# A change to a kernel

A Trainium2 kernel in raw Bass. Each change is traced through the code before it is run; then its result is given, and at the end why.

## The inputs

From the reference program:

~~~python
kernel_name = 'mk_metaformer_d1_conv_nchw128_r2_2fcd9e'
~~~

The reference program's inputs, by name, type and shape:

~~~text
x: float32 [4, 64, 32, 32]
L0_conv_offset_w: float32 [18, 64, 3, 3]
L0_conv_offset_b: float32 [18]
L0_conv_mask_w: float32 [9, 64, 3, 3]
L0_conv_mask_b: float32 [9]
L0_conv_weight: float32 [64, 64, 3, 3]
L0_conv_bn_gamma: float32 [64]
L0_conv_bn_beta: float32 [64]
L0_conv_bn_mean: float32 [64]
L0_conv_bn_var: float32 [64]
L0_ffn_sigma: float32 [16]
L0_ffn_phi: float32 [2048, 16]
L0_ffn_M_u: float32 [4, 3, 64, 64]
L0_ffn_M_phi_plus: float32 [4, 16, 64, 64]
L0_ffn_M_phi_minus: float32 [4, 16, 64, 64]
L0_ffn_log_weights: float32 [4]
L0_ffn_gumbel: float32 [4]
~~~

## The kernel

This version passes the check below. Parts that the changes do not touch are left out, as marked.

~~~python
import numpy as np
import concourse.bass as bass
from concourse import mybir
from contextlib import ExitStack
F32, F16, I32 = mybir.dt.float32, mybir.dt.float16, mybir.dt.int32
ALU, ACT, AX = mybir.AluOpType, mybir.ActivationFunctionType, mybir.AxisListType
P = 128
B, C, H, W = 4, 64, 32, 32
T = H * W
BP = B // 2
NJ = T // (2 * P)
NQ = BP * NJ
NR = 2 * NQ
BLK = 4
TAPS = 9
NOFF = 3 * TAPS
NCH = 32
ROW = 4 * C
SIDE = H + 1
PH, PW = H + 2, W + 2
K = 16
HALF = T // 2
BRANCHES = 4
HLEN = HALF + 2
HPAD = P + 2
HROW = HPAD + HALF + 2
START = 2
LN1_EPS, LN2_EPS, BN_EPS = 1e-6, 1e-5, 1e-5
U_SCALE = 32.0
PHI_SCALE = 256.0
SEGS = [(0, HALF // 8), (HALF // 8, HALF // 4), (HALF // 4, HALF // 2), (HALF // 2, HALF)]
RSQRT_SEED = float(0x5F3759DF)
TAP_HALVES = (range(0, 5), range(5, 9))
NCOL = P + 1
WARM_UP = 9
HOSTED_AT = ((3, 4, 5, 10), (11, 12, 13, 15))
def metaformer_kernel(nc, x, offset_w, offset_b, mask_w, mask_b, weight, gamma, beta, mean, var,
                      sigma, phi, m_u, m_plus, m_minus, log_weights, gumbel, ident_in, grid_in, first_row_in, out):
    ctx = ExitStack()
    with ctx:
        def sb(name, shape, dt=F32):
            return ctx.enter_context(nc.sbuf_tensor(name, shape, dt))
        def sem(name):
            return ctx.enter_context(nc.semaphore(name))
        def dram(name, shape, dt=F32):
            return nc.dram_tensor(name, shape, dt, kind="Internal").ap()
        def ap(a, offset, dims):
            return bass.AP(a.tensor, offset, dims)
        padded = dram("padded", [B, PH, PW, C])
        table = [dram(f"corner_table{i}", [2 * SIDE * SIDE, ROW]) for i in range(BP)]
        hankel = dram("filter_rows", [K, 4, HROW], F16)
        ident_swap = sb("ident_swap", [P, 3, P])
        ident, swap = ident_swap[:, 0, :], ident_swap[:, 1, :]
        fold = ident_swap[:, 2, 0:C]
        grid = sb("grid", [P, 8, NOFF])
        first_row = sb("first_row", [P, BLK])
        zeros = sb("zeros", [P, PW * C // 16])
        ones = sb("ones", [K, P])
        off_bias = sb("off_bias", [P, NOFF])
        w_off = sb("w_off", [P, TAPS, NCH])
        w_scaled = sb("w_scaled", [C, TAPS * C])
        w_main = sb("w_main", [P, 5, C])
        bn_col = sb("bn_col", [C, 2])
        bn_row = sb("bn_row", [P, 4, C])
        x_tok = sb("x_tok", [P, NQ, 2, 2, C])
        stat = sb("stat", [P, 6, 16])
        offs = sb("offs", [P, NQ, BLK, NOFF])
        mask = sb("mask", [P, NQ, BLK, TAPS])
        pos = sb("pos", [P, BLK, TAPS, 2])
        pos_i = sb("pos_i", [P, BLK, TAPS, 2], I32)
        corner = sb("corner", [P, BLK, TAPS, 2])
        frac = sb("frac", [P, BLK, TAPS, 2])
# ... lines 73 to 76 left out
        G = sb("G", [P, BLK, TAPS, ROW])
        V = sb("V", [P, 2, TAPS * C])
# ... lines 79 to 84 left out
        st2 = sb("st2", [P, 6, 2])
        u_tok = sb("u_tok", [P, 2 * C])
        u_hi = sb("u_hi", [P, NQ, 2, 2, C], F16)
        u_lo = sb("u_lo", [P, NQ, 2, 2, C], F16)
# ... lines 89 to 94 left out
        mu_raw = sb("mu_raw", [C, BRANCHES, 3 * C])
        mu = sb("mu", [P, 4, 3, C])
        u_conv = sb("u_conv", [P, 2, 2, 2, P])
        o_sb = sb("o_sb", [P, 2, 2 * P])
# ... lines 99 to 103 left out
        m_raw = filt[:, late:late + 4096].rearrange("d (r m k e) -> d r m (k e)", r=BRANCHES, m=2, k=8)
        n_pad_flat = filt[:, late + 4096:late + 4096 + BP * PH * PW]
        n_pad = n_pad_flat.rearrange("c (b y x) -> c b y x", b=BP, y=PH)
        off_ch = filt[:, late + 6408:late + 7432].rearrange("n (b s) -> n b s", b=2)
        w_raw = filt[0:C, late + 7432:late + 8008]
        x_ch = mixw_flat[:, 0:BP * T].rearrange("c (b t) -> c b t", b=BP)
        x_rev = mixw_flat[:, BP * T:2 * BP * T].rearrange("c (b t) -> c b t", b=BP)
        w_off_dup = mixw_flat[0:NOFF, 4096:5248].rearrange("o (t h c) -> o t h c", t=TAPS, h=2)
        w_off_raw = mixw_flat[0:NOFF, 5248:5824]
        f_rows = mixw_flat[0:K, 5824:5824 + 2 * HROW].bitcast(F16).rearrange("k (p h c) -> k p h c", p=2, h=2)
        phi_sb = mixw_flat[:, 7112:7240].rearrange("s (j p k) -> s j p k", j=NJ, p=2)
        n_uT = sb("n_uT", [P, 2 * BP * (1 + HALF)])
        n_tok = n_uT[:, 0:NQ * 4 * C].rearrange("s (q b p c) -> s q b p c", q=NQ, b=2, p=2)
        uT = n_uT[:].rearrange("c (p b a) -> c p b a", p=2, b=BP)
        bank = [ctx.enter_context(nc.psum_tensor(f"bank{i}", [P, 512], F32)) for i in range(8)]
        conv_ps, acc_ps = bank[0:2], bank[2:4]
# ... lines 120 to 122 left out
        wts = bank[7][:, 0:2 * BLK * TAPS * 4].rearrange("s (z k t n) -> s z k t n", z=2, k=BLK, t=TAPS)
        tok_ps = [a[:, 256:256 + P] for a in acc_ps]
        y_ps, y_chan_ps = tail_ps[:, 256:256 + 2 * C], tail_ps[:, 384:384 + P]
        s_x = [sem(f"s_x{i}") for i in range(BP)]
        s_ident, s_const, s_woff, s_w, s_bn, s_phi, s_mats, s_small = (
            sem(n) for n in ("s_ident", "s_const", "s_woff", "s_w", "s_bn", "s_phi", "s_mats", "s_small"))
        ones_ready = sem("ones_ready")
        zeroed, border_stored, padded_stored = sem("zeroed"), sem("border_stored"), [sem(f"padded_stored{i}") for i in range(BP)]
        table_stored = [sem(f"table_stored{i}") for i in range(BP)]
        x_reversed = sem("x_reversed")
        x_turned, x_copied, n_ready, n_turned, n_copied = (
# ... lines 134 to 145 left out
        v_ready = [sem(f"v_ready{i}") for i in range(2)]
        val_copied, y_done, y_exp, y_used, u_ready = (
            sem(n) for n in ("val_copied", "y_done", "y_exp", "y_used", "u_ready"))
        val_turned, y_convolved, y_copied = sem("val_turned"), sem("y_convolved"), sem("y_copied")
        u_turned, u_copied = sem("u_turned"), sem("u_copied")
        filt_loaded = [sem(f"filt_loaded{k}") for k in range(K)]
        conv_done = [sem(f"conv_done{i}") for i in range(2)]
# ... lines 153 to 157 left out
        N_SMALL = 3
        N_MATS = 5 * BRANCHES
        block = ctx.enter_context(nc.Block())
        def load_matrices(engine, i, m):
            for r in range(BRANCHES):
                for kh in range(2):
                    engine.dma_start(m_raw[C * kh:C * kh + C, r, i, :].rearrange("d (k e) -> d k e", k=8),
                                     ap(m, (r * K + 8 * kh) * C * C, [[C, C], [C * C, 8], [1, C]])).then_inc(s_mats, 16)
        @block.sync
        def _(sp):
            sp.dma_start(ident_swap[:], ident_in).then_inc(s_ident, 16)
            for bp in range(BP):
                sp.dma_start(x_ch[:, bp, :], ap(x, bp * 2 * C * T, [[T, P], [1, T]])).then_inc(s_x[bp], 16)
            sp.dma_start(w_off_raw[0:2 * TAPS, :], ap(offset_w, 0, [[C * TAPS, 2 * TAPS], [1, C * TAPS]])).then_inc(s_woff, 16)
            sp.dma_start(w_off_raw[2 * TAPS:NOFF, :], ap(mask_w, 0, [[C * TAPS, TAPS], [1, C * TAPS]])).then_inc(s_woff, 16)
            sp.dma_start(grid[:], grid_in).then_inc(s_const, 16)
            sp.dma_start(first_row[:], first_row_in).then_inc(s_const, 16)
            sp.dma_start(off_bias[:, 0:2 * TAPS], ap(offset_b, 0, [[0, P], [1, 2 * TAPS]])).then_inc(s_const, 16)
            sp.dma_start(off_bias[:, 2 * TAPS:NOFF], ap(mask_b, 0, [[0, P], [1, TAPS]])).then_inc(s_const, 16)
            sp.dma_start(phi_sb, ap(phi, 0, [[2 * K, P], [2 * P * K, NJ], [1, 2 * K]]).rearrange("s j (p k) -> s j p k", p=2)
                         ).then_inc(s_phi, 16)
            sp.wait_ge(zeroed, 1)
            edge = PW * C
            for b in range(B):
                for r in (0, PH - 1):
                    sp.dma_start(ap(padded, (b * PH + r) * edge, [[edge // 16, 16], [1, edge // 16]]),
                                 zeros[0:16, :]).then_inc(border_stored, 16)
            for col in (0, PW - 1):
                sp.dma_start(ap(padded, edge + col * C, [[PH * edge, B], [edge, H], [1, C]]),
                             zeros[:, 0:C]).then_inc(border_stored, 16)
            load_matrices(sp, 0, m_plus)
            sp.wait_ge(border_stored, 16 * (2 * B + 2))
            def store_table(bp):
                sp.wait_ge(n_ready, bp + 1)
                for j in range(NJ):
                    for b2 in range(2):
                        b = 2 * bp + b2
                        dst = ap(padded, ((b * PH + 1 + H - 8 * (j + 1)) * PW + 1) * C, [[edge, 8], [2 * C, 16], [1, 2 * C]])
                        sp.dma_start(dst, n_tok[:, 4 * bp + j, b2].rearrange("s p c -> s (p c)")).then_inc(padded_stored[bp], 16)
                sp.wait_ge(padded_stored[bp], 16 * 2 * NJ)
                for b2 in range(2):
                    for cy in range(2):
                        sp.dma_start(ap(table[bp], b2 * SIDE * SIDE * ROW + cy * 2 * C, [[SIDE * ROW, SIDE], [ROW, SIDE], [1, 2 * C]]),
                                     ap(padded, ((2 * bp + b2) * PH + cy) * edge, [[edge, SIDE], [C, SIDE], [1, 2 * C]])
                                     ).then_inc(table_stored[bp], 16)
            def load_filters(ks):
                for k in ks:
                    sp.dma_start(filt_h[:, k].rearrange("s p h c -> s (p h) c"),
                                 ap(hankel, k * 4 * HROW + HPAD - 2 - (P - 1), [[1, P], [HROW, 4], [1, HLEN]])
                                 ).then_inc(filt_loaded[k], 16)
            store_table(0)
            sp.wait_ge(f_rows_ready, 1)
            sp.dma_start(ap(hankel, 0, [[4 * HROW, K], [1, 4 * HROW]]), f_rows.rearrange("k p h c -> k (p h c)")
                         ).then_inc(f_rows_stored, 16)
            sp.wait_ge(f_rows_stored, 16)
            load_filters(range(8))
            store_table(1)
            sp.wait_ge(mats_summed, 4 * BRANCHES)
            sp.wait_ge(off_turned, BP)
            sp.wait_ge(w_ready, 2)
            load_filters(range(8, K))
        @block.gpsimd
        def _(pool):
            pool.memset(zeros[:], 0.0).then_inc(zeroed, 1)
            pool.memset(n_pad_flat, 0.0)
            pool.memset(w_off[:], 0.0).then_inc(zeroed, 1)
            for bp in range(BP):
                pool.wait_ge(table_stored[bp], 16 * 4)
                for q in range(4 * bp, 4 * bp + 4):
                    pool.wait_ge(idx_ready, q + 1)
                    for k in range(BLK):
                        pool.wait_ge(v_ready[k % 2], START + 2 * q + k // 2 - 1)
                        pool.sem_inc(pool_marks, 1)
                        for tap in range(TAPS):
                            pool.indirect_dma_start(
                                G[:, k, tap, :], None, table[bp],
                                bass.IndirectOffsetOnAxis(ap=idx[:, q % 2, k, tap:tap + 1], axis=0)
                            ).then_inc(gathered[k], 16)
        @block.vector
        def _(dve):
            steps = [0]
            def link(ins):
                steps[0] += 1
                ins.then_inc(dve_step, 1)
                dve.wait_ge(dve_step, steps[0])
            def rsqrt(y, v, t):
                link(dve.tensor_scalar(t.bitcast(I32), v.bitcast(I32), 1, None, ALU.logical_shift_right))
                link(dve.tensor_scalar(y.bitcast(I32), t.bitcast(I32), -1.0, RSQRT_SEED, ALU.mult, ALU.add))
                for _ in range(3):
                    link(dve.scalar_tensor_tensor(t, y, -0.5, y, ALU.mult, ALU.mult))
                    link(dve.tensor_tensor(t, t, v, ALU.mult))
                    link(dve.scalar_tensor_tensor(y, t, 1.5, y, ALU.add, ALU.mult))
            for s in (*v_ready, y_used):
                dve.sem_inc(s, START)
            dve.memset(ones[:], 1.0).then_inc(ones_ready, 1)
            dve.memset(f_rows, 0.0)
# ... lines 254 to 279 left out
            def offsets(bp):
                dve.wait_ge(off_turned, bp + 1)
                for b2 in range(2):
                    dst = offs[:, 4 * bp:4 * bp + 4, b2::2, :].rearrange("s (g j) p n -> s g (j p) n", g=2)
                    src = off_bank[bp][:, 256 * b2:256 * b2 + 256].rearrange("s (m g n) -> s g m n", m=4, g=2)
                    last = dve.tensor_tensor(dst, grid[:].rearrange("s (g m) n -> s g m n", g=2), src[:, :, :, 0:NOFF], ALU.subtract)
                last.then_inc(off_copied, 1)
                dve.wait_ge(off_copied, bp + 1)
            def masks(bp):
                m = mask[:, 4 * bp:4 * bp + 4].rearrange("s q k t -> s (q k t)")
                dve.wait_ge(mask_exp, bp + 1)
                link(dve.tensor_scalar(m, m, 1.0, None, ALU.add))
                link(dve.reciprocal(m, m))
# ... lines 293 to 314 left out
            def branch_logits():
                dve.wait_ge(s_small, 16 * N_SMALL)
                link(dve.tensor_tensor(br[:, 2, :], br[:, 0, :], br[:, 1, :], ALU.add))
                link(dve.tensor_reduce(br[:, 3, 0:1], br[:, 2, :], AX.X, ALU.max))
                dve.tensor_scalar(br[:, 4, :], br[:, 2, :], br[:, 3, 0:1], None, ALU.subtract).then_inc(br_ready, 1)
                for r in range(BRANCHES):
                    dve.memset(br[:, 8, r:r + 1], float(BRANCHES - r))
# ... lines 322 to 342 left out
            def spectrum_scales():
                rsqrt(sig[:, 1, :], sig[:, 0, :], sig[:, 2, :])
                link(dve.tensor_tensor(sig[:, 1, :], sig[:, 1, :], sig[:, 0, :], ALU.mult))
                rsqrt(sig[:, 3, :], sig[:, 1, :], sig[:, 2, :])
                link(dve.tensor_tensor(sig[:, 3, :], sig[:, 3, :], sig[:, 1, :], ALU.mult))
# ... lines 348 to 363 left out
            def filter_rows():
                dve.wait_ge(phi_turned, 1)
                for par in range(2):
                    last = dve.tensor_reduce(f_max[:, 2 + par:3 + par], val_ps[par][0:K, :], AX.X, ALU.max, apply_absolute_value=True)
                link(last)
                link(dve.tensor_tensor(f_max[:, 0:1], f_max[:, 2:3], f_max[:, 3:4], ALU.max))
                link(dve.tensor_scalar(f_max[:, 0:1], f_max[:, 0:1], 1e-30, 1.0 / PHI_SCALE, ALU.max, ALU.mult))
                link(dve.reciprocal(f_max[:, 1:2], f_max[:, 0:1]))
                for par in range(2):
                    row = f_rows[:, par, :, HPAD:HPAD + HALF]
                    link(dve.tensor_scalar(row[:, 0, :], val_ps[par][0:K, :], f_max[:, 1:2], None, ALU.mult))
                    last = dve.scalar_tensor_tensor(row[:, 1, :], val_ps[par][0:K, :], f_max[:, 1:2], row[:, 0, :], ALU.mult, ALU.subtract)
# ... lines 376 to 378 left out
            def weigh(q, p, b2):
                k = 2 * p + b2
                dve.wait_ge(gathered[k], 16 * TAPS * (q + 1))
                g = G[:, k].rearrange("s t (n c) -> s (t n) c", c=C)
                w = wts[:, q % 2, k].rearrange("s t n -> s (t n)").unsqueeze(2).broadcast_to([P, 4 * TAPS, C])
                link(dve.tensor_tensor(g, g, w, ALU.mult))
                link(dve.tensor_tensor(G[:, k, :, 0:2 * C], G[:, k, :, 0:2 * C], G[:, k, :, 2 * C:4 * C], ALU.add))
                if b2 == 0:
                    dve.wait_ge(val_turned, START + 2 * q + p)
                dve.tensor_tensor(V[:, b2].rearrange("s (t c) -> s t c", c=C), G[:, k, :, 0:C], G[:, k, :, C:2 * C], ALU.add
                                  ).then_inc(v_ready[b2], 1)
            def activate(q, p):
                r = 2 * q + p
                x2 = x_tok[:, q, p]
                dve.wait_ge(y_exp, r + 1)
                link(dve.tensor_scalar(expo[:], expo[:], 1.0, None, ALU.add))
                link(dve.reciprocal(sil[:], expo[:]))
                dve.tensor_tensor(sil[:], y_ps.rearrange("s (b c) -> s b c", b=2), sil[:], ALU.mult).then_inc(y_used, 1)
                dve.wait_ge(y_used, START + r + 1)
                link(dve.tensor_tensor(x2, x2, sil[:], ALU.add))
            def normalise(q, p):
                r = 2 * q + p
                x2 = x_tok[:, q, p]
                hi, lo = u_hi[:, q, :, p], u_lo[:, q, :, p]
                u = u_tok[:].rearrange("s (b c) -> s b c", b=2)
                link(dve.tensor_reduce(st2[:, 0, :], x2, AX.X, ALU.add))
                link(dve.tensor_scalar(st2[:, 1, :], st2[:, 0, :], 1.0 / C, None, ALU.mult))
# ... lines 406 to 409 left out
                rsqrt(st2[:, 4, :], st2[:, 3, :], st2[:, 5, :])
                dve.wait_ge(u_turned, START + r)
                link(dve.tensor_tensor(u, cen[:],
                                       st2[:, 4, :].unsqueeze(2).broadcast_to([P, 2, C]), ALU.mult))
                link(dve.tensor_scalar(hi, u, U_SCALE, None, ALU.mult))
                dve.scalar_tensor_tensor(lo, u, U_SCALE, hi, ALU.mult, ALU.subtract).then_inc(u_ready, 1)
            def finish(q, p):
                activate(q, p)
                normalise(q, p)
# ... lines 419 to 427 left out
            normalise_pixels(1)
            dve.wait_ge(n_ready, BP)
            dve.memset(vT[C:C + 1, :, 4, :], 1.0).then_inc(ones_ready, 1)
            main_weights()
# ... lines 432 to 436 left out
            dve.wait_ge(padded_stored[1], 16 * 2 * NJ)
            dve.memset(uT[:, :, :, 0:1], 0.0).then_inc(uT_zeroed, 1)
            dve.wait_ge(f_scale_ready, 1)
            dve.scalar_tensor_tensor(f_scale[:], scale_ps[:, 0:K], 1.0 / U_SCALE, sig[:, 3, :], ALU.mult, ALU.mult
# ... lines 441 to 460 left out
        def _(act):
            for i, v in enumerate((sigma, log_weights, gumbel)):
                dst = sig[:, 0, :] if i == 0 else br[:, i - 1, :]
                act.dma_start(dst, ap(v, 0, [[0, P], [1, K if i == 0 else BRANCHES]])).then_inc(s_small, 16)
            act.dma_start(w_raw, ap(weight, 0, [[C * TAPS, C], [1, C * TAPS]])).then_inc(s_w, 16)
            for i, v in enumerate((gamma, var)):
                act.dma_start(bn_col[:, i:i + 1], ap(v, 0, [[1, C], [1, 1]])).then_inc(s_bn, 16)
            for i, v in enumerate((gamma, beta, mean, var)):
                act.dma_start(bn_row[C:C + 1, i, :], ap(v, 0, [[C, 1], [1, C]])).then_inc(s_bn, 16)
            for s in (u_copied, *conv_copied):
                act.sem_inc(s, START)
            act.wait_ge(ones_ready, 1)
            act.activation(f_max[:, 0:1], ones[:, 0:1], ACT.Exp)
            for g in range(4):
                bp, jj = divmod(g, 2)
                act.wait_ge(x_turned, g + 1)
                act.copy(x_tok[:, 4 * bp + 2 * jj:4 * bp + 2 * jj + 2].rearrange("s q p b c -> s (q p b c)"),
                         bank[g][:]).then_inc(x_copied, 1)
            act.wait_ge(woff_turned, 1)
# ... lines 480 to 482 left out
            for r in range(BRANCHES):
                act.dma_start(mu_raw[:, r, :].rearrange("d (i e) -> d i e", i=3),
                              ap(m_u, r * 3 * C * C, [[C, C], [C * C, 3], [1, C]])).then_inc(s_mats, 16)
            def lay_out_normalised(bp):
                for jj in range(2):
                    act.wait_ge(n_turned, 2 * bp + jj + 1)
                    for p in range(2):
                        last = act.copy(n_pad[:, bp, 17 - 16 * jj:33 - 16 * jj, 2 - p:2 - p + W - 1:2],
                                        bank[2 + jj][:, 256 * p:256 * p + 256].rearrange("c (y x) -> c y x", x=16))
                    last.then_inc(n_copied, 1)
            def lay_out_offsets(bp):
                act.wait_ge(off_done, bp + 1)
                if bp:
                    act.wait_ge(off_turned, bp)
                act.copy(off_ch[:, 0, :], bank[0][:])
                act.copy(off_ch[:, 1, :], bank[1][:]).then_inc(off_laid, 1)
            def exp_masks(bp):
                act.wait_ge(off_copied, bp + 1)
                qs = slice(4 * bp, 4 * bp + 4)
                act.activation(mask[:, qs].rearrange("s q k t -> s (q k) t"),
                               offs[:, qs].rearrange("s q k n -> s (q k) n")[:, :, 2 * TAPS:NOFF], ACT.Exp).then_inc(mask_exp, 1)
            lay_out_normalised(0)
            act.wait_ge(br_ready, 1)
            act.activation(br[:, 5, :], br[:, 4, :], ACT.Exp, accum_out=br[:, 3, 1:2]).then_inc(br_exp, 1)
            lay_out_offsets(0)
            exp_masks(0)
            act.wait_ge(f_rows_stored, 16)
            for r in range(BRANCHES):
                for b in range(4):
                    act.wait_ge(mats_summed, 4 * r + b + 1)
                    act.copy(mixw[:, 3 - r, b // 2, 512 * (b % 2):512 * (b % 2) + 512], bank[b][:]).then_inc(mats_ready, 1)
                act.wait_ge(mu_summed, r + 1)
                act.copy(mu[:, 3 - r].rearrange("d i e -> d (i e)"), bank[6][:, 0:3 * C]).then_inc(mu_ready, 1)
            lay_out_normalised(1)
            lay_out_offsets(1)
            act.wait_ge(w_turned, 1)
            act.copy(w_main[:, 0:4, :], bank[6][:, 0:4 * C].rearrange("k (t o) -> k t o", t=4))
            act.copy(w_main[0:C, 4, :], bank[6][0:C, 4 * C:5 * C]).then_inc(w_copied, 1)
            def copy_values(r):
                act.wait_ge(val_turned, START + r + 1)
                for b2 in range(2):
                    act.copy(vT[:, b2, 0:4, :], val_ps[b2][:].rearrange("k (m s) -> k m s", m=4))
                act.copy(vT[0:C, :, 4, :], tail_ps[0:C, 0:256].rearrange("k (b s) -> k b s", b=2)).then_inc(val_copied, 1)
            def copy_convolved(r):
                act.wait_ge(y_convolved, r + 1)
                act.copy(y_chan[:], y_chan_ps).then_inc(y_copied, 1)
            def exp_y(r):
                act.wait_ge(y_done, r + 1)
                act.wait_ge(y_used, START + r)
                act.activation(expo[:], y_ps.rearrange("s (b c) -> s b c", b=2), ACT.Exp, scale=-1.0).then_inc(y_exp, 1)
            def copy_tokens(r):
                q, p = divmod(r, 2)
                act.wait_ge(u_turned, START + r + 1)
                act.copy(uT[:, p, q // NJ, 1 + P * (q % NJ):1 + P * (q % NJ) + P],
                         tok_ps[q % 2]).then_inc(u_copied, 1)
            copy_values(0)
            copy_convolved(0)
            exp_y(0)
            exp_masks(1)
            act.wait_ge(uT_zeroed, 1)
            copy_tokens(0)
            copy_values(1)
            copy_convolved(1)
            exp_y(1)
            copy_tokens(1)
            act.wait_ge(f_scale_done, 1)
            def copy_products(n, k):
                for b2 in range(2):
                    act.wait_ge(conv_done[b2], K * n + k + 1)
                    if n % NJ == 0:
                        act.activation(u_conv[:, k % 2, b2], conv_ps[b2][:, 0:2 * P].rearrange("c (p a) -> c p a", p=2), ACT.Copy,
                                       scale=f_scale[:, k:k + 1]).then_inc(conv_copied[b2], 1)
                        continue
                    for src in range(2):
                        half = slice(C * src, C * src + C)
                        c = conv_ps[b2][half, :]
                        first, stride = ((1, NCOL), (NCOL, 1 - NCOL))[src]
                        c = bass.AP(c.tensor, c.offset + first, [c.ap[0], [stride, 2], [1, P]])
                        last = act.activation(u_conv[half, k % 2, b2], c, ACT.Copy, scale=f_scale[half, k:k + 1])
                    last.then_inc(conv_copied[b2], 1)
            for n in range(NQ):
                for k in range(K):
                    copy_products(n, k)
                    if n == NQ - 1:
                        continue
                    for p, (values_at, y_at, turn_at, tokens_at) in enumerate(HOSTED_AT):
                        r = 2 * n + 2 + p
                        if k == values_at:
                            copy_values(r)
                        if k == y_at:
                            copy_convolved(r)
                        if k == turn_at:
                            exp_y(r)
                        if k == tokens_at:
                            copy_tokens(r)
                act.wait_ge(pass_mixed, n + 1)
                if n >= 2:
                    act.wait_ge(out_stored[n % 2], 16 * (n // 2))
                act.copy(o_sb[:, n % 2, :].rearrange("e (a p) -> e p a", p=2),
                         acc_ps[n % 2][:, 0:2 * P].rearrange("e (p a) -> e p a", p=2)).then_inc(out_copied, 1)
                act.wait_ge(out_copied, n + 1)
                act.dma_start(ap(out, (n // NJ) * 2 * C * T + 2 * P * (n % NJ), [[T, P], [1, 2 * P]]),
                              o_sb[:, n % 2, :]).then_inc(out_stored[n % 2], 16)
            for stored in out_stored:
                act.wait_ge(stored, 16 * NQ // 2)
        @block.tensor
        def _(pe):
            for s in (val_turned, u_turned):
                pe.sem_inc(s, START)
            pe.wait_ge(s_ident, 16)
            for g in range(4):
                bp, jj = divmod(g, 2)
                if jj == 0:
                    pe.wait_ge(x_reversed, bp + 1)
                for j2 in range(2):
                    for p in range(2):
                        t = T - 255 - 256 * (2 * jj + j2) - p
                        last = pe.transpose(bank[g][:, P * (2 * j2 + p):P * (2 * j2 + p) + P], x_rev[:, bp, t:t + 255:2], ident)
                last.then_inc(x_turned, 1)
            pe.wait_ge(woff_ready, 1)
            for t in range(TAPS):
                last = pe.transpose(bank[6][:, NOFF * t:NOFF * t + NOFF], w_off_dup[:, t].rearrange("o h c -> o (h c)"),
                                    ident[0:NOFF, 0:NOFF])
            last.then_inc(woff_turned, 1)
            pe.wait_ge(s_phi, 16)
            for par in range(2):
                for j in range(NJ):
                    last = pe.transpose(val_ps[par][0:K, P * j:P * j + P], phi_sb[:, j, par, :], ident)
            last.then_inc(phi_turned, 1)
            def keep_warm(n):
                for _ in range(n):
                    pe.matmul(bank[6][:, 0:3 * P], ident, ident_swap[:].rearrange("s m c -> s (m c)"), start=True, stop=True)
            def turn_normalised(bp):
                pe.wait_ge(n_ready, bp + 1)
                pe.wait_ge(x_copied, 4)
                if bp:
                    pe.wait_ge(mats_ready, 4 * BRANCHES)
                for jj in range(2):
                    for j2 in range(2):
                        for p in range(2):
                            for b2 in range(2):
                                last = pe.matmul(bank[2 + jj][C * b2:C * b2 + C, 256 * p + P * (1 - j2):256 * p + P * (1 - j2) + P],
                                                 n_tok[:, 4 * bp + 2 * jj + j2, b2, 1 - p, :], ident, start=True, stop=True)
                    last.then_inc(n_turned, 1)
            def convolve_offsets(bp):
# ... lines 628 to 631 left out
                for t in range(len(TAP_HALVES[0])):
                    for b2 in range(2):
                        for tg in range(2):
# ... lines 635 to 638 left out
                            for jj in range(2):
                                half = slice(C * b2, C * b2 + C)
                                y0, x0 = 18 - 16 * jj - dy, 2 - dx
                                a = n_pad[half, bp, y0:y0 + 16, x0:x0 + W - 1:2]
                                a = bass.AP(a.tensor, a.offset, [a.ap[0], [1, 2], *a.ap[1:]])
                                group = NCH * (2 * tg + jj)
                                last = pe.matmul(bank[b2][group:group + NCH, :], w_off[half, tap, :], a,
                                                 start=(t == 0), stop=(tap == TAP_HALVES[tg][-1]))
                last.then_inc(off_done, 1)
            def turn_offsets(bp):
                pe.wait_ge(off_laid, bp + 1)
                if bp:
                    pe.wait_ge(off_copied, bp)
                for b2 in range(2):
                    for j2 in range(2):
                        for p in range(2):
                            col = 64 * (4 * b2 + 2 * j2 + p)
                            src = 256 * (1 - p) + P * (1 - j2)
                            last = pe.matmul(off_bank[bp][:, col:col + 64], off_ch[:, b2, src:src + P], fold, start=True, stop=True)
                last.then_inc(off_turned, 1)
            pe.wait_ge(woff_copied, 1)
# ... lines 660 to 666 left out
            for r in range(BRANCHES):
                for p in range(2):
                    for kh in range(2):
                        rows = slice(C * kh, C * kh + C)
                        b = 2 * p + kh
                        if r:
                            pe.wait_ge(mats_ready, 4 * (r - 1) + b + 1)
                        pe.matmul(bank[b][:], w_diag[rows, r, 0, :], m_raw[rows, r, 0],
                                  start=(r == 0), stop=False, skip_group_check=True)
                        pe.matmul(bank[b][:], w_diag[rows, r, 1 + p, :], m_raw[rows, r, 1],
                                  start=False, stop=(r == BRANCHES - 1), skip_group_check=True).then_inc(mats_summed, 1)
                if r:
                    pe.wait_ge(mu_ready, r)
                pe.matmul(bank[6][:, 0:3 * C], w_diag[0:C, r, 0, :], mu_raw[:, r, :], start=(r == 0),
                          stop=(r == BRANCHES - 1), skip_group_check=True).then_inc(mu_summed, 1)
            turn_normalised(1)
            convolve_offsets(1)
            turn_offsets(1)
            pe.wait_ge(w_ready, 2)
            pe.wait_ge(mu_ready, BRANCHES)
            for m in range(5):
                rows = min(P, (TAPS - 2 * m) * C)
                last = pe.transpose(bank[6][0:rows, C * m:C * m + C], w_scaled[:, P * m:P * m + rows], ident[0:C, 0:C])
            last.then_inc(w_turned, 1)
            pe.wait_ge(diag_ready, 1)
            pe.matmul(scale_ps[:, 0:K], ones[:], f_diag[:], start=True, stop=True).then_inc(f_scale_ready, 1)
            def turn_values(r):
                for b2 in range(2):
                    pe.wait_ge(v_ready[b2], START + r + 1)
                pe.wait_ge(y_used, START + r)
                for b2 in range(2):
                    for m in range(4):
                        pe.transpose(val_ps[b2][:, P * m:P * m + P], V[:, b2, P * m:P * m + P], ident)
                    last = pe.transpose(tail_ps[0:C, P * b2:P * b2 + P], V[:, b2, 4 * P:4 * P + C], ident)
                last.then_inc(val_turned, 1)
            def convolve_values(r):
                pe.wait_ge(val_copied, r + 1)
                pe.sem_inc(pe_marks, 1)
                for m in range(5):
                    rows = min(P, (TAPS - 2 * m) * C + 1)
                    for b2 in range(2):
                        last = pe.matmul(y_chan_ps[C * b2:C * b2 + C, :], w_main[0:rows, m, :], vT[0:rows, b2, m, :],
                                         start=(m == 0), stop=(m == 4))
                last.then_inc(y_convolved, 1)
            def turn_convolved(r):
                pe.wait_ge(y_copied, r + 1)
                pe.transpose(y_ps, y_chan[:], ident).then_inc(y_done, 1)
            def turn_tokens(r):
                pe.wait_ge(u_ready, r + 1)
                pe.wait_ge(u_copied, START + r)
                pe.matmul(tok_ps[r // 2 % 2], u_tok[:], swap, start=True, stop=True).then_inc(u_turned, 1)
            pe.wait_ge(w_copied, 1)
            pe.wait_ge(ones_ready, 2)
            pe.wait_ge(f_scale_done, 1)
            for r in range(2):
                turn_values(r)
                convolve_values(r)
                turn_convolved(r)
                turn_tokens(r)
            for n in range(NQ):
                bp, j = divmod(n, NJ)
                seg0, nseg = unit_ranges(j)
                acc = acc_ps[n % 2]
                ranges = [(s, max(SEGS[s][0], P * j) - P * j, min(SEGS[s][1], P * j + P) - P * j)
                          for s in range(seg0, seg0 + nseg)]
                def convolve(k):
                    if n == 0:
                        pe.wait_ge(filt_loaded[k], 16)
                    for b2 in range(2):
                        pe.wait_ge(conv_copied[b2], START + K * n + k)
                        if j == 0:
                            for e, (u, part) in enumerate(((u_hi, 0), (u_hi, 1), (u_lo, 0))):
                                for src in range(2):
                                    h = filt_h[:, k, src, part, 2 - src:2 - src + P]
                                    h = bass.AP(h.tensor, h.offset, [h.ap[0], [(1, -1)[src] * 2 * HLEN + src, 2], [1, P]])
                                    last = pe.matmul(conv_ps[b2][C * src:C * src + C, 0:2 * P].rearrange("c (p a) -> c p a", p=2),
                                                     u[:, NJ * bp, b2, src], h, start=(e == 0), stop=(e == 2))
                            last.then_inc(conv_done[b2], 1)
                            continue
                        for j2 in range(j + 1):
                            c0 = 1 + P * (j - j2)
                            for e, (u, part) in enumerate(((u_hi, 0), (u_hi, 1), (u_lo, 0))):
                                h = filt_h[:, k, :, part, c0:c0 + NCOL]
                                last = pe.matmul(conv_ps[b2][:, 0:2 * NCOL].rearrange("c (t a) -> c t a", t=2),
                                                 u[:, NJ * bp + j2, b2].rearrange("s p c -> s (p c)"), h,
                                                 start=(j2 == 0 and e == 0), stop=(j2 == j and e == 2))
                        last.then_inc(conv_done[b2], 1)
                def mix(k):
                    for b2 in range(2):
                        pe.wait_ge(conv_copied[b2], START + K * n + k + 1)
                    pe.sem_inc(pe_marks, 1)
                    for s, a0, a1 in ranges:
                        for p in range(2):
                            for b2 in range(2):
                                last = pe.matmul(acc[C * b2:C * b2 + C, P * p + a0:P * p + a1], mixw[:, s, p, C * k:C * k + C],
                                                 u_conv[:, k % 2, b2, p, a0:a1], start=False, stop=False,
                                                 skip_group_check=True)
                    return last
                if n >= 2:
                    pe.wait_ge(out_copied, n - 1)
                pe.wait_ge(u_copied, START + 2 * n + 2)
                for p in range(2):
                    pe.matmul(acc[:, P * p:P * p + P], x_tok[:, n, p].rearrange("s b c -> s (b c)"), swap,
                              start=p == 0, stop=False, skip_group_check=True)
                for lag in range(3):
                    (src, shift), (src1, shift1) = [((p - lag) % 2, (p - lag) // 2) for p in range(2)]
                    for s, a0, a1 in ranges:
                        for b2 in range(2):
                            half = slice(C * b2, C * b2 + C)
                            u = uT[half, src, bp, 1 + P * j + shift + a0:1 + P * j + shift + a1]
                            u = bass.AP(u.tensor, u.offset, [u.ap[0], [(src1 - src) * BP * (1 + HALF) + shift1 - shift, 2], u.ap[-1]])
                            pe.matmul(acc[half, 0:2 * P].rearrange("e (p a) -> e p a", p=2)[:, :, a0:a1], mu[half, s, lag, :], u,
                                      start=False, stop=False, skip_group_check=True)
                for k in range(K):
                    convolve(k)
                    if k:
                        mix(k - 1)
                    if n == NQ - 1:
                        continue
                    for p, (values_at, y_at, turn_at, tokens_at) in enumerate(HOSTED_AT):
                        r = 2 * n + 2 + p
                        if k == values_at:
                            turn_values(r)
                        if k == y_at:
                            convolve_values(r)
                        if k == turn_at:
                            turn_convolved(r)
                        if k == tokens_at:
                            turn_tokens(r)
                mix(K - 1).then_inc(pass_mixed, 1)
def unit_ranges(j):
    hit = [s for s, (a, b) in enumerate(SEGS) if a < P * (j + 1) and b > P * j]
    return hit[0], len(hit)
_INS = ['x', 'L0_conv_offset_w', 'L0_conv_offset_b', 'L0_conv_mask_w', 'L0_conv_mask_b', 'L0_conv_weight',
        'L0_conv_bn_gamma', 'L0_conv_bn_beta', 'L0_conv_bn_mean', 'L0_conv_bn_var', 'L0_ffn_sigma', 'L0_ffn_phi',
        'L0_ffn_M_u', 'L0_ffn_M_phi_plus', 'L0_ffn_M_phi_minus', 'L0_ffn_log_weights', 'L0_ffn_gumbel']
def constants():
    s = P - 1 - np.arange(P)
    grid = np.zeros((P, 2 * NJ, NOFF), np.float32)
    for j in range(NJ):
        for p in range(2):
            for t in range(TAPS):
                grid[:, 2 * j + p, 2 * t] = H + 1 - (8 * j + s // 16 + t // 3)
                grid[:, 2 * j + p, 2 * t + 1] = W + 1 - (2 * (s % 16) + p + t % 3)
    first = np.array([k % 2 * SIDE * SIDE for k in range(BLK)], np.float32)
    return {"ident": np.stack([np.eye(P), np.eye(P)[::-1], np.tile(np.eye(C), (2, 2))], 1).astype(np.float32), "grid": grid, "first_row": np.tile(first, (P, 1))}
def kernel(**inputs):
    import numpy as _np
    import concourse.bacc as _bacc
    from concourse import mybir as _mybir
    from concourse.bass_utils import run_bass_kernel_spmd as _run
    nc = _bacc.Bacc("TRN2", target_bir_lowering=False, num_devices=1)
    arrays, args = {}, []
    for name, a in [(n, inputs[n]) for n in _INS] + list(constants().items()):
        a = _np.ascontiguousarray(a)
        arrays[f"in_{name}_dram"] = a
        args.append(nc.dram_tensor(f"in_{name}_dram", a.shape, _mybir.dt.from_np(a.dtype), kind="ExternalInput").ap())
    args.append(nc.dram_tensor("out_0_dram", (B, C, H, W), _mybir.dt.float32, kind="ExternalOutput").ap())
    metaformer_kernel(nc, *args)
    r = _run(nc, [arrays], core_ids=[0])
    return r.results[0]["out_0_dram"]
~~~

## The check

Each version is built for the chip and then run in the instruction-level simulator with its race detector on. The run must end, and the outputs must be finite and agree with the reference within bounds. A version can fail by a data race, a semaphore race, a deadlock, NaN or inf, wrong values, a read of memory that it has not written, or a refusal by the build. The simulator fills memory that was never written with NaN and refuses most reads of bytes that still belong to an earlier tile.

## Change 1, to the kernel above

~~~diff
--- before.py
+++ after.py
@@ -33,7 +33,8 @@
 TAP_HALVES = (range(0, 5), range(5, 9))
 NCOL = P + 1
 WARM_UP = 9
-HOSTED_AT = ((3, 4, 5, 10), (11, 12, 13, 15))
+HOSTED_AT = ((3, 4, 5), (11, 12, 13))
+TOKENS_AT, LAGS_AT = 10, 3
 def metaformer_kernel(nc, x, offset_w, offset_b, mask_w, mask_b, weight, gamma, beta, mean, var,
                       sigma, phi, m_u, m_plus, m_minus, log_weights, gumbel, ident_in, grid_in, first_row_in, out):
     ctx = ExitStack()
@@ -544,7 +545,6 @@
             copy_values(1)
             copy_convolved(1)
             exp_y(1)
-            copy_tokens(1)
             act.wait_ge(f_scale_done, 1)
             def copy_products(n, k):
                 for b2 in range(2):
@@ -563,9 +563,11 @@
             for n in range(NQ):
                 for k in range(K):
                     copy_products(n, k)
+                    if k == 0:
+                        copy_tokens(2 * n + 1)
                     if n == NQ - 1:
                         continue
-                    for p, (values_at, y_at, turn_at, tokens_at) in enumerate(HOSTED_AT):
+                    for p, (values_at, y_at, turn_at) in enumerate(HOSTED_AT):
                         r = 2 * n + 2 + p
                         if k == values_at:
                             copy_values(r)
@@ -573,8 +575,8 @@
                             copy_convolved(r)
                         if k == turn_at:
                             exp_y(r)
-                        if k == tokens_at:
-                            copy_tokens(r)
+                    if k == TOKENS_AT:
+                        copy_tokens(2 * n + 2)
                 act.wait_ge(pass_mixed, n + 1)
                 if n >= 2:
                     act.wait_ge(out_stored[n % 2], 16 * (n // 2))
@@ -722,7 +724,8 @@
                 turn_values(r)
                 convolve_values(r)
                 turn_convolved(r)
-                turn_tokens(r)
+                if r == 0:
+                    turn_tokens(r)
             for n in range(NQ):
                 bp, j = divmod(n, NJ)
                 seg0, nseg = unit_ranges(j)
@@ -735,6 +738,8 @@
                     for b2 in range(2):
                         pe.wait_ge(conv_copied[b2], START + K * n + k)
                         if j == 0:
+                            if k == 0 and b2 == 0:
+                                pe.wait_ge(u_ready, 2 * n + 2)
                             for e, (u, part) in enumerate(((u_hi, 0), (u_hi, 1), (u_lo, 0))):
                                 for src in range(2):
                                     h = filt_h[:, k, src, part, 2 - src:2 - src + P]
@@ -744,6 +749,8 @@
                             last.then_inc(conv_done[b2], 1)
                             continue
                         for j2 in range(j + 1):
+                            if k == 0 and b2 == 0 and j2 == j:
+                                pe.wait_ge(u_ready, 2 * n + 2)
                             c0 = 1 + P * (j - j2)
                             for e, (u, part) in enumerate(((u_hi, 0), (u_hi, 1), (u_lo, 0))):
                                 h = filt_h[:, k, :, part, c0:c0 + NCOL]
@@ -764,26 +771,33 @@
                     return last
                 if n >= 2:
                     pe.wait_ge(out_copied, n - 1)
-                pe.wait_ge(u_copied, START + 2 * n + 2)
-                for p in range(2):
-                    pe.matmul(acc[:, P * p:P * p + P], x_tok[:, n, p].rearrange("s b c -> s (b c)"), swap,
-                              start=p == 0, stop=False, skip_group_check=True)
-                for lag in range(3):
-                    (src, shift), (src1, shift1) = [((p - lag) % 2, (p - lag) // 2) for p in range(2)]
-                    for s, a0, a1 in ranges:
-                        for b2 in range(2):
-                            half = slice(C * b2, C * b2 + C)
-                            u = uT[half, src, bp, 1 + P * j + shift + a0:1 + P * j + shift + a1]
-                            u = bass.AP(u.tensor, u.offset, [u.ap[0], [(src1 - src) * BP * (1 + HALF) + shift1 - shift, 2], u.ap[-1]])
-                            pe.matmul(acc[half, 0:2 * P].rearrange("e (p a) -> e p a", p=2)[:, :, a0:a1], mu[half, s, lag, :], u,
-                                      start=False, stop=False, skip_group_check=True)
+                def add_lags():
+                    pe.wait_ge(u_copied, START + 2 * n + 2)
+                    pe.matmul(acc[:, P:2 * P], x_tok[:, n, 1].rearrange("s b c -> s (b c)"), swap,
+                              start=False, stop=False, skip_group_check=True)
+                    for lag in range(3):
+                        (src, shift), (src1, shift1) = [((p - lag) % 2, (p - lag) // 2) for p in range(2)]
+                        for s, a0, a1 in ranges:
+                            for b2 in range(2):
+                                half = slice(C * b2, C * b2 + C)
+                                u = uT[half, src, bp, 1 + P * j + shift + a0:1 + P * j + shift + a1]
+                                u = bass.AP(u.tensor, u.offset, [u.ap[0], [(src1 - src) * BP * (1 + HALF) + shift1 - shift, 2], u.ap[-1]])
+                                pe.matmul(acc[half, 0:2 * P].rearrange("e (p a) -> e p a", p=2)[:, :, a0:a1], mu[half, s, lag, :], u,
+                                          start=False, stop=False, skip_group_check=True)
+                pe.wait_ge(u_ready, 2 * n + 1)
+                pe.matmul(acc[:, 0:P], x_tok[:, n, 0].rearrange("s b c -> s (b c)"), swap,
+                          start=True, stop=False, skip_group_check=True)
                 for k in range(K):
                     convolve(k)
+                    if k == 0:
+                        turn_tokens(2 * n + 1)
                     if k:
                         mix(k - 1)
+                    if k == LAGS_AT:
+                        add_lags()
                     if n == NQ - 1:
                         continue
-                    for p, (values_at, y_at, turn_at, tokens_at) in enumerate(HOSTED_AT):
+                    for p, (values_at, y_at, turn_at) in enumerate(HOSTED_AT):
                         r = 2 * n + 2 + p
                         if k == values_at:
                             turn_values(r)
@@ -791,8 +805,8 @@
                             convolve_values(r)
                         if k == turn_at:
                             turn_convolved(r)
-                        if k == tokens_at:
-                            turn_tokens(r)
+                    if k == TOKENS_AT:
+                        turn_tokens(2 * n + 2)
                 mix(K - 1).then_inc(pass_mixed, 1)
 def unit_ranges(j):
     hit = [s for s, (a, b) in enumerate(SEGS) if a < P * (j + 1) and b > P * j]
~~~

### Trace

1. The diff, hunk by hunk.
- `HOSTED_AT` loses its fourth column; `TOKENS_AT, LAGS_AT = 10, 3` are new.
- ACT prologue: `copy_tokens(1)` removed (reads `tok_ps[0]`, writes `uT`, increments `u_copied`).
- ACT loop: `copy_tokens(2n+1)` after `copy_products(n, 0)`; `copy_tokens(2n+2)` at k=10; the k=15 call is gone.
- PE prologue: `turn_tokens` only for r=0.
- PE `convolve`: `wait_ge(u_ready, 2n+2)` before the reads of the newest `u_hi`/`u_lo`.
- PE pass start: residual for p=0 alone with `start=True`; residual p=1 and the lags move to `add_lags` at k=3.
- PE loop: `turn_tokens(2n+1)` after `convolve(0)`; `turn_tokens(2n+2)` at k=10.

2. Token order. PE turns r=0 in the prologue, then pass n turns 2n+1 at k=0 and, for n<7, 2n+2 at k=10: 0, 1, 2, 3, ..., 14, 15. Pass 7 turns 15 at k=0, before the `continue`. ACT copies in the same sequence. With START=2, `u_turned` reaches 2+r+1 after turn r, and `copy_tokens(r)` waits START+r+1. All 16 occur on both sides.

3. Does `turn_tokens(2n+1)` deadlock? It waits `u_ready` >= 2n+2 and `u_copied` >= START+2n+1, meaning tokens 0..2n copied. For n=0, `copy_tokens(0)` lies in the ACT prologue. For n=3, token 6 is copied by ACT at pass 2, k=10, after `copy_products(2,10)`, which needs only `convolve(10)` of pass 2. Before `turn_tokens(7)` PE has finished pass 2. This wait resolves.

4. Does DVE deliver `u_ready` 2n+2 in time? `normalise(r)` waits `u_turned` >= START+r before writing `u_tok`, so token r-1 must be turned. For r=1, token 0 is turned in the prologue. For r=2n+1, token 2n is turned at k=10 of pass n-1. `finish(2n+1)` needs `y_exp` for that r: `exp_y` at k=13 of pass n-1, fed by PE `turn_convolved` at k=13. Those precede pass n in both queues. For r=2n+2, activated after `exp_y` at k=5, normalise waits token 2n+1 turned at k=0 of the same pass. No cycle shows; part of normalise and of the main DVE loop is left out.

5. DVE ordering between weigh and finish. `weigh` at b2=0 waits `val_turned` START+2q+p, that is, r values turned. `turn_values(2n+3)` at k=11 needs `v_ready` START+2n+4 on each counter. If DVE runs weigh(2n+3) before finish(2n+2), it needs values 2n+2 turned, at k=3. If afterwards, finish(2n+2) needs `y_exp` at k=5 and token 2n+1 at k=0. Token 2n+2 turned at k=10 needs `u_ready` 2n+3, met by finish(2n+2). For DVE to run weigh(2n+4) before finish(2n+3), weigh needs values 2n+3 turned (k=11), which is earlier than pass n+1. Either sequence moves; the calling loop's lines are partly left out.

6. The delayed wait: `pe.wait_ge(u_ready, 2 * n + 2)` in `convolve(0)` at n=0, j=0: value 2. DVE finish(1) needs `exp_y(1)`, still in the ACT prologue, after which ACT waits `f_scale_done` and then `conv_done`. PE prologue `turn_values(1)` waits `y_used` START+1, after finish(0)'s activate. Does finish(0) need anything removed? It needs `u_turned` START+0, preset. Finish(1) needs token 0 turned, retained. It closes.

7. Does `convolve(0)` read all u written by then? For j=0 the wait precedes both parities, b2=0 first, so b2=1 is covered in the same queue. For j=2, the wait falls at j2==j in the b2=0 group; earlier j2 tiles belong to earlier passes, whose waits covered them. `lo` and `hi` are linked: `hi` is completed by `link` before `lo`, whose increment is `u_ready`. Ordered.

8. `x_tok`. p=0 residual reads `x_tok[:, n, 0]` after `u_ready` 2n+1. `activate` writes x2 through `link` before normalise, so the increment for r=2n follows it. p=1 reads in `add_lags` after `u_copied` START+2n+2: that follows `u_turned` for 2n+1, which followed `u_ready` 2n+2 on PE itself. Ordered. `u_ready` is raised only by DVE, in queue order.

9. `u_copied` in `add_lags` at k=3: ACT must run `copy_tokens(2n+1)`, placed after `copy_products(n,0)`, which waits `conv_done` of k=0. PE has issued these and `turn_tokens(2n+1)` well before k=3. Before that, `convolve(2)` waits `conv_copied` START+Kn+2, met by `copy_products` at k=0 and onward (START=2 gives counts 32n... K n + 2 + k means k-2 copies per pass lead), and `mix(2)` needs `copy_products` 2. ACT does not wait on this pass's `add_lags` before that copy. Closed.

10. Bank sharing now. `tok_ps[i]` is `acc_ps[i][:, 256:384]`; `acc` uses columns 0..255 of the same bank. `turn_tokens(r)` uses index (r//2)%2. Token 2n+1 goes to `acc_ps[n%2]`, which is the bank of the active accumulation in pass n. Its matmul has `start=True`. Previously, for pass n, tokens 2n+2 and 2n+3 went to `acc_ps[(n+1)%2]`, the other bank. Token 2n+2 still does.

11. What does that start do? The Trainium skill's PSUM page states that a matmul with `first_mm` clears the has_written bits of the whole 2 KiB bank over the quadrants written, not the data, and that a later matmul without it overwrites where the bit is clear. `turn_tokens(2n+1)` writes 128 partitions, so all four quadrants are cleared. In pass n the sequence is: residual p=0 into columns 0..127, `start=True`, bits set; `convolve(0)` in banks 0/1; then `turn_tokens(2n+1)` with `start=True, stop=True` into columns 256..383 of the same bank, clearing bits of columns 0..127.

12. The next write to `acc[:, 0:P]` is at k=1: `convolve(1)`, then `mix(0)` with `start=False`. Unit ranges at n=0, j=0: SEGS are (0,64),(64,128),(128,256),(256,512); j=0 covers a0..a1 = 0..64 and 64..128. For each column of p=0, the first `mix(0)` matmul finds its bit clear and overwrites. So the residual `x_tok[:, n, 0]` is lost from columns 0..127, for both halves C*b2: halves lie in different quadrants, all cleared. Is the p=0 residual added again? `add_lags` adds only `x_tok[:, n, 1]` at `acc[:, P:2 * P]`. Nothing restores it.

13. Could `mix(0)` or the p=1 part be lost too? Columns 128..255: mix(0) overwrites on clear bits, then mix(1), mix(2), the residual and lags add. These are right. Token 2n+2 at k=10 has index (n+1)%2, the other bank, so the current accumulation survives. Only the even-pixel residual vanishes, in all eight passes.

14. Is an ordering fault met earlier? ACT reads `tok_ps[n%2]` for token 2n+1 while PE may write the same bank: `mix(0)` at k=1 writes columns 0..255 of `acc_ps[n%2]`. The PSUM page makes concurrent access of two engines to one bank × quadrant a collision, even at disjoint columns. ACT order is `copy_products(n,0)` then `copy_tokens(2n+1)`; PE's `mix(0)` waits `conv_copied` START+Kn+1, met after `copy_products(n,0)`, before the token copy. PE's next waits are `convolve(1)`: START+Kn+1, with START meaning copies up to Kn-1, already met. So nothing orders `copy_tokens(2n+1)` against `mix(0)` to the same bank; they can overlap on hardware. The bytes are disjoint, 256..383 against 0..255.

15. Does the old code have such an overlap? Its token copies ran in the other bank, and pass start waited `u_copied` START+2n+2 before any write to `acc`, which closed it. That wait has moved to k=3, past `mix(0)`, `mix(1)` and `mix(2)`. Token 2n+2 is copied in the other bank, and the next pass writes it after `u_ready` 2n+1 only; ACT copied it following `copy_products(n,10)`, and `mix(15)` waited on copies 11 to 15, later in ACT's queue, so the read is ordered through semaphores attached to later ACT instructions.

16. Weighing. The lost residual is certain on every schedule: finite, wrong by the whole skip connection at every even pixel. The bank overlap in step 14 is real in the code. Whether the detector flags accesses to disjoint columns of a bank is the uncertainty; it could be met before the comparison. The forecast is wrong values from the cleared bits, with a PSUM bank race as second.

Verdict before the run: it gives wrong values (chance of passing: 3 in 100).

### Result

The version failed with a data race.

~~~text
PsumBankConflict: PSUM bank conflict (core 0): PE WRITE(bank2) and the earlier Activation READ(bank2) both use PSUM bank 2, partitions 0-31, and nothing orders them: the earlier instruction is Activation instruction #79 and engine PE is only synchronized with Activation instructions through #78.
Prior Instruction I-2683 : ACT TensorCopy wait:S[u_turned]>=4 out=[dt.float32@n_uT_set+1027:[[2052, 128], [1, 128]]] in=[dt.float32@bank2_set+256:[[512, 128], [1, 128]]]  update:S[u_copied]++1
Current Instruction I-3925 :  PE Matmult out=[dt.float32@bank2_set:[[512, 64], [1, 64]]] in=[dt.float32@u_conv_set:[[1024, 128], [1, 64]], dt.float32@mixw_set:[[8192, 128], [1, 64]]] start_tensor_calc=False stop_tensor_calc=False tile_size=(128, 64) tile_position=(0, 0) 
~~~

## Trying a fix

Step 14 found this: instruction #79, I-2683, is `copy_tokens(1)` reading bank2 from column 256, and I-3925 is a `mix(0)` write to bank2, columns 0-63. Odd tokens need the other accumulator bank, after its output copy; that also cures step 12's lost residual.

~~~diff
--- before.py
+++ after.py
@@ -536,5 +536,5 @@
                 act.wait_ge(u_turned, START + r + 1)
                 act.copy(uT[:, p, q // NJ, 1 + P * (q % NJ):1 + P * (q % NJ) + P],
-                         tok_ps[q % 2]).then_inc(u_copied, 1)
+                         tok_ps[(r + 1) // 2 % 2]).then_inc(u_copied, 1)
             copy_values(0)
             copy_convolved(0)
@@ -717,5 +717,5 @@
                 pe.wait_ge(u_ready, r + 1)
                 pe.wait_ge(u_copied, START + r)
-                pe.matmul(tok_ps[r // 2 % 2], u_tok[:], swap, start=True, stop=True).then_inc(u_turned, 1)
+                pe.matmul(tok_ps[(r + 1) // 2 % 2], u_tok[:], swap, start=True, stop=True).then_inc(u_turned, 1)
             pe.wait_ge(w_copied, 1)
             pe.wait_ge(ones_ready, 2)
@@ -791,4 +791,6 @@
                     convolve(k)
                     if k == 0:
+                        if n:
+                            pe.wait_ge(out_copied, n)
                         turn_tokens(2 * n + 1)
                     if k:
~~~

Tokens 2n+1 and 2n+2 now both use `acc_ps[(n + 1) % 2]`, so pass n's bits and bank stay untouched. The `out_copied` wait at n orders the turn after the previous output copy, which ACT runs before `copy_products(n, 0)`, so no cycle arises. Token 2n+2 is still ordered by `u_copied`, and its copy by `mix(11)`. The left-out DVE loop is the remaining risk, since it may order `finish` differently in later passes. Chance of passing: 84 in 100.

The patched version passed the check.

The run confirms that odd tokens in the other bank, turned after the output copy, meet no conflict in any pass; the patched version was not run on a chip. It cures the fault and keeps the delayed tokens. Given up is any overlap of `turn_tokens(2n+1)` with the previous output copy. A turn after `convolve(1)` needs no `out_copied` wait, since ACT queues `copy_products(n, 0)` behind that copy. No hunk was tested alone.

## Why change 1 failed

The deciding rule comes from the message and the Trainium skill's PSUM page: two engines in one bank and quadrant at once collide, disjoint columns included, with wrong data. Before the change, the `u_copied` wait at START + 2n + 2 stood ahead of the first write to `acc`. Now nothing orders `mix(0)` behind the read by `copy_tokens(2 * n + 1)` in the same bank. A run on a chip would be harmed when these two overlap (not run); the page's bit clearing also loses a residual.

The trace in hindsight. The ranking in step 16 failed, not the search. Step 14 had the exact pair, yet step 16 left open "Whether the detector flags accesses to disjoint columns of a bank". The PSUM page guards by bank and quadrant, not address, and a missing order is there whatever the timing; it is met in pass 0, before outputs are compared.

Steps 9 and 14 misread START. `conv_copied` is raised by START at the outset, so START gives no lead: `pe.wait_ge(conv_copied[b2], START + K * n + k)` at k = 1 needs `copy_products(n, 0)`, not only copies of earlier passes. The conclusion of step 14 stands, since the token copy comes after that one. Step 15 gives the next pass's wait as `u_ready` 2n+1; in pass n + 1 the line waits for 2n + 3, and from pass 2 on a wait for `out_copied` stands before it. Its conclusion, which rests on `mix(15)`, holds.

The lost residual of steps 11 and 12 follows from the skill's rule on `first_mm`, but no run shows it, as the check stopped first. The patched version does not have it: during pass n the bank of `acc` sees no other matmul with `start=True` after the residual's own.

To carry over. When a wait moves later past writes to a PSUM bank, check every other engine that may still read or write any columns of that bank in the same quadrant, and rank an unordered pair ahead of wrong values, because the checker meets it before comparing outputs.
